# A change to a kernel

A Trainium2 kernel in raw Bass. Each change is traced through the code before it is run; then its result is given, and at the end why.

## The inputs

The reference program's inputs, by name, type and shape:

~~~text
x: float32 [32, 64, 256]
ctx_2048: float32 [32, 64, 256]
g_xattn: float32 [1]
g_ffn: float32 [1]
L0_ffn_router_weight: float32 [64, 256]
L0_ffn_gate_up_proj: float32 [64, 256, 256]
L0_ffn_down_proj: float32 [64, 256, 128]
~~~

## The kernel

This version passes the check below. Parts that the changes do not touch are left out, as marked.

~~~python
from contextlib import ExitStack
import concourse.bass as bass
from concourse import mybir
F32 = mybir.dt.float32
BF16 = mybir.dt.bfloat16
F32R = mybir.dt.float32r
I32 = mybir.dt.int32
U16 = mybir.dt.uint16
ALU = mybir.AluOpType
ACT = mybir.ActivationFunctionType
AX_X = mybir.AxisListType.X
P = 128
D = 256
B, S = 32, 64
TOK = B * S
N_HEAD = 8
HR = S // N_HEAD
TILES = TOK // P
HPT = P // HR
G = 4
J = HPT // G
GROUPS = HPT // 2
MT = D // P
# ... lines 24 to 27 left out
E = 64
I = 128
K8 = 8
CAP = TOK + P
MAIN = 320
ROWS_J = (P, P, MAIN - 2 * P)
NJ = len(ROWS_J)
DEST = D
ROW = DEST + E // 2
DUMMY = E * CAP
SLOTS = 8
WS = 4
# ... lines 40 to 42 left out
YS = 4
# ... lines 44 to 46 left out
PW = 3
XS = 4
TAB_OPS = 21
TAB_N = 2 * NO + E + 1
class Turn:
    def __init__(self, b):
        self.b = b
    def tile(self, d):
        return self.b + d
    def slot(self, d):
        return (self.b + d) % PW
    def count(self, d, per_tile, extra):
        return (self.b + d) * per_tile + extra
    def slot_count(self, d, per_use, extra=0):
        return ((self.b + d) // PW + 1) * per_use + extra
    def row_slot(self, d):
        return (self.b + d) % XS
    def row_slot_count(self, d, per_use):
        return ((self.b + d) // XS + 1) * per_use
    def has(self, d):
        return 0 <= self.b + d < TILES
def need(eng, sem, value):
    if isinstance(value, int) and value <= 0:
        return
    eng.wait_ge(sem, value)
PARTS = 2
QK = PARTS * PARTS * HR
MAXR = 2 * QK
ROWS_K = MAXR + PARTS * GROUPS
def head(u, j):
# ... lines 77 to 83 stand in the diff
            return ctx.enter_context(nc.sbuf_tensor(name, shape, dt))
        def sem(name):
            return ctx.enter_context(nc.semaphore(name))
        q_scr = nc.dram_tensor("q_scr", [PW, PARTS, HR, HPT * D], F32, kind="Internal").ap()
        k_scr = nc.dram_tensor("k_scr", [PW, PARTS, HR, HPT * D], F32, kind="Internal").ap()
        x_rows = nc.dram_tensor("x_rows", [DUMMY + P, ROW], F32, kind="Internal").ap()
        y_rows = nc.dram_tensor("y_rows", [TOK * K8 + P, D], F32, kind="Internal").ap()
        X = sb("X", [P, TILES, D])
# ... lines 92 to 95 left out
        V = sb("V", [P, PW, MT, VW])
# ... lines 97 to 100 left out
        O2 = sb("O2", [P, 2 * D])
        RD = sb("RD", [P, MT * HPT])
        N = sb("N", [P, MT, HR, HPT])
# ... lines 104 to 107 left out
        MV2 = sb("MV2", [P, PW, 2])
        RS2 = sb("RS2", [P, PW, 2])
        XN2 = sb("XN2", [P, XS, ROW])
        XT2 = sb("XT2", [P, PW, D])
        RW = sb("RW", [P, MT, E])
        NM = sb("NM", [P, PW, 1])
        EX = sb("EX", [P, PW, E])
        SE = sb("SE", [P, PW, 1])
# ... lines 116 to 119 left out
        MASK = sb("MASK", [P, PW, E], BF16)
        SEEN = sb("SEEN", [P, PW, E], BF16)
        SL = sb("SL", [P, PW, E])
# ... lines 123 to 125 left out
        TG = sb("TG", [P, 2])
        GIN = sb("GIN", [P, 2])
        IDENT = sb("IDENT", [P, P])
        UPPER = sb("UPPER", [P, P], BF16)
        ONES = sb("ONES", [P, P], BF16)
# ... lines 131 to 134 left out
        BASE1 = sb("BASE1", [P, E])
# ... lines 136 to 160 left out
        def exps(at, n, d):
            return EXPS[:, at:at + n * d].rearrange("p (n d) -> p n d", d=d)
# ... lines 163 to 165 left out
        Y = exps(2 * MT * MAIN + 4 * MAIN, 2 * YS, D).rearrange("p (b j) d -> p b j d", j=2)
        Y3 = exps(2 * MT * MAIN + 4 * MAIN + 2 * YS * D, 2, D)
        with ExitStack() as attention:
            QC = attention.enter_context(nc.sbuf_tensor("QC", [P, PW, GROUPS, D], F32R))
            KP = attention.enter_context(nc.sbuf_tensor("KP", [P, PW, HPT, D], F32R))
        with ExitStack() as experts:
            XE = experts.enter_context(nc.sbuf_tensor("XE", [P, SLOTS, 2, ROW], F32))
            X3 = experts.enter_context(nc.sbuf_tensor("X3", [P, SLOTS // 2, ROW], F32))
            WP = experts.enter_context(nc.sbuf_tensor("WP", [P, WS, PARTS, WCOLS], F32R))
            XTP = experts.enter_context(nc.sbuf_tensor("XTP", [P, 2, PARTS, MT, 2 * MAIN], F32R))
            HP = experts.enter_context(nc.sbuf_tensor("HP", [P, 2, PARTS, MAIN], F32R))
            experts.enter_context(nc.sbuf_tensor("GAP", [P, P], F32))
            W = experts.enter_context(nc.sbuf_tensor("W", [P, SLOTS, WCOLS], F32))
        ACC = sb("ACC", [P, AS, K8, D])
        OT = sb("OT", [P, FS, D])
        SC = ctx.enter_context(nc.psum_tensor("SC", [P, 2, 2, 512], F32))
        ST = ctx.enter_context(nc.psum_tensor("ST", [P, 3, 512], F32))
        OX = ctx.enter_context(nc.psum_tensor("OX", [P, 512], F32))
        MISC = ST[:, 2, :]
        MISC_MAX = MISC[MAXR:ROWS_K, 0:D]
        MISC_MAX4 = bass.AP(MISC_MAX.tensor, MISC_MAX.offset, [list(MISC_MAX.ap[0]), [0, GROUPS // 2], [1, D]])
        MISC_E = MISC[:, D:D + E]
# ... lines 188 to 193 stand in the diff
        x_in = [sem(f"x_in{n}") for n in range(4)]
        gates_in = sem("gates_in")
        router_in = sem("router_in")
# ... lines 197 to 218 left out
        max_done = sem("max_done")
        max_split = sem("max_split")
        max_put = sem("max_put")
# ... lines 222 to 227 stand in the diff
        o_copied = sem("o_copied")
        o_turned = sem("o_turned")
        inverted = sem("inverted")
        weighed = sem("weighed")
        att = sem("att")
        rstd2 = sem("rstd2")
        bias2 = sem("bias2")
        norm2 = sem("norm2")
        xt_copied = sem("xt_copied")
        route = sem("route")
        rexp = sem("rexp")
        place = sem("place")
# ... lines 240 to 299 left out
            at = j * P if n % 2 == 0 else (j * P + ROWS_J[2]) % MAIN
            return slice(at, at + ROWS_J[j])
        def more(i, n):
# ... lines 303 to 310 stand in the diff
            xt = x.rearrange("(t p) d -> p t d", p=P)
            sp.dma_start(KR[:, 0], keys[0]).then_inc(kr_in[0], 16)
            sp.dma_start(X[:, 0:2, :], xt[:, 0:2, :]).then_inc(x_in[0], 16)
# ... lines 314 to 328 left out
            def q_read(T, d):
# ... lines 330 to 332 left out
                for j in range(2):
                    for c in range(2):
                        to = QK * j + QK // 2 * c
                        sp.dma_start(QC[to:to + QK // 2, s].bitcast(F32).rearrange("r (p g) d -> r p (g d)", p=2),
                                     strips(q_scr, s, j)).then_inc(q_in[s], 16)
            def k_read(T, d):
# ... lines 339 to 341 left out
                for j in range(2):
                    for at, of, n in ((0, 0, 2 * HR), (2 * HR, HR, HR), (3 * HR, 0, HR)):
                        to = QK * j + at
# ... lines 345 to 356 left out
            sp.dma_start(RW[:, :, :], rwt.rearrange("(k p) e -> p k e", p=P)).then_inc(router_in, 16)
            def load_weights(i, n):
                e = i * SLOTS + n
                sp.dma_start(W[:, n, :], wexp[bass.ds(e, 1)].rearrange("a p c -> (a p) c")).then_inc(w_in[n], 16)
            def turn(T):
# ... lines 362 to 368 left out
                if T.b in (0, 2):
                    a, b = (4, 8) if T.b == 0 else (8, TILES)
                    sp.dma_start(X[:, a:b, :], xt[:, a:b, :]).then_inc(x_in[2 + T.b // 2], 16)
                if T.has(1):
                    s1 = T.slot(1)
                    need(sp, pv_done, T.count(-1, J, 0))
                    sp.dma_start(V[:, s1], vals[T.tile(1)]).then_inc(v_in[s1], 16)
# ... lines 376 to 385 stand in the diff
                sp.wait_ge(k_in[n], 6 * uses)
                sp.wait_ge(q_in[n], 4 * uses)
                sp.wait_ge(v_in[n], uses)
                sp.wait_ge(k_out[n], uses)
                sp.wait_ge(q_out[n], uses)
            sp.wait_ge(st_done, HPT * TILES)
            def load_rows(i, n):
                e = i * SLOTS + n
                count = sp.value_load(TAB[0:1, bass.ds(e + 2 * NO, 1)], min_val=0, max_val=TOK)
                def rows(behind, m):
                    at = e * CAP + (count - behind) * (count > behind) if behind else e * CAP + count
                    return x_rows[bass.ds(sp.snap(at).with_bounds(min_val=0, max_val=DUMMY - P), m), :]
                sp.dma_start(XE[:, n, 0, :], rows(0, P)).then_inc(xe_in[n], 16)
                sp.dma_start(XE[:, n, 1, :], rows(P, P)).then_inc(xe_in[n], 16)
                sp.dma_start(X3[half(n), n // 2, :], rows(P + ROWS_J[2], ROWS_J[2])).then_inc(x3_in[n // 2], 16)
            for n in range(XS):
                sp.wait_ge(dispatched[n], 16 * K8 * len(range(n, TILES, XS)))
# ... lines 403 to 431 left out
            for h in range(FS // 2):
                sp.wait_ge(stored[h], 16 * TILES // FS)
        @block.gpsimd
        def _(pool):
            nc.gpsimd.memset(IDENT[:, :], 0.0).then_inc(pool_const, 1)
            nc.gpsimd.memset(UPPER[:, :], 1.0).then_inc(pool_const, 1)
            nc.gpsimd.memset(ONES[:, :], 1.0).then_inc(pool_const, 1)
# ... lines 439 to 442 left out
            nc.gpsimd.iota(ROWS8_I[:, :].rearrange("p (t k) -> p t k", k=K8), pattern=[[P * K8, TILES], [1, K8]], base=0,
                           channel_multiplier=K8).then_inc(pool_const, 1)
# ... lines 445 to 462 left out
            def fill(n):
                if n < E // 4:
                    to = bass.AP(x_rows.tensor, 4 * n * CAP * ROW, [[2 * ROW, P // 2], [CAP * ROW, 4], [1, 2 * ROW]])
                    of = bass.AP(FILL[:, :, :].tensor, 0, [[2 * ROW, P // 2], [0, 4], [1, 2 * ROW]])
                    return pool.dma_start(to, of).then_inc(filled, 16)
                return pool.dma_start(x_rows[DUMMY:DUMMY + P, :], FILL[:, 0, :]).then_inc(filled, 16)
            def deviation(T, d, mv, rs, ready, per_tile, done):
                s = T.slot(d)
                need(pool, ready, T.count(d, per_tile, per_tile))
                nc.gpsimd.tensor_tensor(rs[:, s, 0:1], mv[:, s, 1:2], NHALF[:, :], ALU.pow).then_inc(done, 1)
# ... lines 473 to 479 left out
            def fills(T, k):
                n = 2 * T.b + k if T.b < TWO_FILLS else T.b + TWO_FILLS
                if n < FILLS and (k == 0 or T.b < TWO_FILLS):
                    pool.wait_ge(scored, UNITS * T.b + 4 * k + 1)
                    fill(n)
            def keep(T):
                if T.has(-5):
                    need(pool, ranked, T.count(-5, 1, 1))
                    nc.gpsimd.tensor_copy(GOES[:, T.b - 5], XN2[:, T.row_slot(-5), DEST:ROW].bitcast(U16)).then_inc(kept, 1)
            def dispatch(T, a, b):
                if T.has(-5):
                    rows = T.row_slot(-5)
                    if a == 0:
# ... lines 493 to 499 stand in the diff
            for n in range(2):
                deviation(Turn(0), n, MV1, RS1, ln1, 3, rstd1)
                key_low(Turn(0), n)
# ... lines 503 to 508 left out
            def turn(T):
                if T.has(2):
                    deviation(T, 2, MV1, RS1, ln1, 3, rstd1)
                if T.has(2):
                    key_low(T, 2)
                if T.has(-3):
                    deviation(T, -3, MV2, RS2, att, 4, rstd2)
                fills(T, 0)
                dispatch(T, 0, 3)
                fills(T, 1)
# ... lines 519 to 524 stand in the diff
                e = i * SLOTS + n
                hold(pool, POOL_H, indexed, e * 2 + 2)
                for j in range(2):
                    hold(pool, POOL_H, y_weighted, e * NJ + (j + 1))
                    if j and more(i, n + 4):
                        hold(pool, POOL_H, xt_high, e + 5)
                    pool.indirect_dma_start(
                        y_rows, bass.IndirectOffsetOnAxis(ap=IDXE[:, n % YS, j:j + 1], axis=0),
                        Y[:, n % YS, j, :], None, bounds_check=TOK * K8 - 1, oob_is_err=False).then_inc(sent[n % YS], 16)
                if n % 2:
# ... lines 535 to 537 left out
                    pool.indirect_dma_start(
                        y_rows, bass.IndirectOffsetOnAxis(ap=IDX3[:, n // 2 % 2, :], axis=0),
                        Y3[:, n // 2 % 2, :], None, bounds_check=TOK * K8 - 1, oob_is_err=False).then_inc(sent3[n // 2 % 2], 16)
# ... lines 541 to 547 left out
            with pool.If(over > 0):
                pool.sem_inc(o_free, 1)
                with pool.Fori(0, NO) as i:
                    hold(pool, POOL_H, o_weighted, i * 2 + 2)
                    pool.indirect_dma_start(
                        y_rows, bass.IndirectOffsetOnAxis(ap=IDXO[:, :], axis=0),
                        Y[:, 0, 0, :], None, bounds_check=TOK * K8 - 1, oob_is_err=False).then_inc(o_added, 16)
# ... lines 555 to 557 left out
        def _(dve):
            nc.vector.memset(SEEN[:, 0, :], 0.0).then_inc(dve_const, 1)
            nc.vector.memset(ONESF[:, :], 1.0).then_inc(dve_const, 1)
            nc.vector.memset(MXR[:, :, :, 0:MAXR].bitcast(F32), 0.0).then_inc(dve_const, 1)
            def bias(T, d, mv, rs, ready, done):
                s = T.slot(d)
                need(dve, ready, T.count(d, 1, 1))
                nc.vector.tensor_scalar(rs[:, s, 1:2], mv[:, s, 0:1], rs[:, s, 0:1], -1.0, ALU.mult, ALU.mult
                                        ).then_inc(done, 1)
            def ln1_stats(T, d):
# ... lines 568 to 576 left out
                nc.vector.tensor_scalar(MV1[:, s, 1:2], MV1[:, s, 1:2], EPS, None, ALU.add).then_inc(ln1, 1)
# ... lines 578 to 584 left out
            def take_max(T, u):
                need(dve, scored, T.count(0, UNITS, u + 1))
                nc.vector.tensor_reduce(MX[:, u // 4].rearrange("p r (j g) -> p j r g", j=2)[:, :, :, group(u) % 4],
                                        SC[:, u % 2, :, :].rearrange("p j (r n) -> p j r n", r=MT),
                                        axis=AX_X, op=ALU.max, negate=True).then_inc(max_done, 1)
            def split_max(T, h):
                need(dve, misc_a if h else misc_b, T.count(0, 1, 0))
                need(dve, max_done, T.count(0, UNITS, 4 * h + 4))
                nc.vector.tensor_copy(MXS[:, h, :, 0], MX[:, h]).then_inc(max_split, 1)
                need(dve, max_split, T.count(0, 4, 2 * h + 1))
                nc.vector.tensor_tensor(MXS[:, h, :, 1], MX[:, h], MXS[:, h, :, 0].bitcast(F32), ALU.subtract
# ... lines 596 to 603 stand in the diff
            def ln2(T):
                s = T.slot(-3)
                need(dve, att, T.count(-3, 4, 2))
                nc.vector.bn_aggr(MV2[:, s], ST2[:, s]).then_inc(att, 1)
                need(dve, att, T.count(-3, 4, 3))
                nc.vector.tensor_scalar(MV2[:, s, 1:2], MV2[:, s, 1:2], EPS, None, ALU.add).then_inc(att, 1)
            def weigh(T):
                heads = OX[:, :].rearrange("p (g w) -> p g w", w=32)[:, :, 0:2 * VC].rearrange("p g (b c) -> p g b c", c=VC)
                need(dve, o_turned, T.count(-2, 1, 1))
                nc.vector.reciprocal(RD[:, :].rearrange("p (g b) -> p g b", b=2), heads[:, :, :, HR]).then_inc(inverted, 1)
                need(dve, inverted, T.count(-2, 1, 1))
                for r in range(MT):
                    inv = RD[:, r * HPT:(r + 1) * HPT]
                    nc.vector.tensor_tensor(N[:, r].rearrange("p c (g b) -> p g b c", b=2), heads[:, r * GROUPS:(r + 1) * GROUPS, :, 0:HR],
                                            bass.AP(inv.tensor, inv.offset, [list(inv.ap[0]), [2, GROUPS], [1, 2], [0, HR]]),
# ... lines 619 to 630 stand in the diff
                nc.vector.tensor_tensor(SLM[:, s], SL[:, s], MASK[:, s], ALU.mult).then_inc(place, 1)
                need(dve, place, T.count(-5, 4, 2))
                nc.vector.max(S8[:, s], SLM[:, s]).then_inc(place, 1)
                need(dve, place, T.count(-5, 4, 3))
                nc.vector.tensor_scalar(IDX[:, T.row_slot(-5)], S8[:, s], -1.0, None, ALU.add).then_inc(place, 1)
            def route_rest(T):
                s = T.slot(-4)
                need(dve, rexp, T.count(-4, 1, 1))
                nc.vector.reciprocal(RSE[:, s], SE[:, s]).then_inc(route, 1)
                need(dve, route, T.count(-4, 8, 2))
                nc.vector.tensor_scalar(PR[:, s], EX[:, s], RSE[:, s], None, ALU.mult).then_inc(route, 1)
                hold(dve, DVE_H, route, T.count(-4, 8, 3))
                nc.vector.max(TOP[:, s], PR[:, s]).then_inc(route, 1)
                hold(dve, DVE_H, route, T.count(-4, 8, 4))
                nc.vector.match_replace(REST[:, s], TOP[:, s], PR[:, s], -1.0).then_inc(route, 1)
                need(dve, route, T.count(-4, 8, 5))
                nc.vector.tensor_scalar(MASK[:, s], REST[:, s], 0.0, None, ALU.is_lt).then_inc(route, 1)
                need(dve, route, T.count(-4, 8, 6))
                nc.vector.tensor_tensor(PRM[:, T.b - 4], PR[:, s], MASK[:, s], ALU.mult).then_inc(route, 1)
                nc.vector.tensor_tensor(SEEN[:, T.slot(-3)], SEEN[:, s], MASK[:, s], ALU.add).then_inc(route, 1)
                if T.has(-4 - XS):
                    need(dve, kept, T.count(-4 - XS, 1, 1))
                nc.vector.tensor_tensor_scan(XN2[:, T.row_slot(-4), DEST:ROW].bitcast(U16), ONES[:, 0:E], MASK[:, s],
                                             BEFORE[:, T.b - 4:T.b - 3], ALU.mult, ALU.add).then_inc(ranked, 1)
            FIRST_PICKS = 2 * (TILES * K8 // 2 - (E - 2 * SLOTS))
            def order_weight(t, at):
                if not (isinstance(at, int) and at == 0):
                    need(dve, picked, at)
                nc.vector.scalar_tensor_tensor(
                    out=PICK[:, :], in0=GOES[:, bass.ds(t, 1), :].rearrange("p a e -> p (a e)"),
                    scalar=ROWS8[:, bass.ds(at, 1)], in1=PRM[:, bass.ds(t, 1), :].rearrange("p a e -> p (a e)"),
                    op0=ALU.is_equal, op1=ALU.mult, accum_out=W8[:, bass.ds(at, 1)]).then_inc(picked, 1)
            def x_at(T, d):
                at = T.tile(d)
                return X[:, at, :]
# ... lines 666 to 679 left out
            nc.vector.tensor_copy(BASE1[:, :], IOTI[:, :]).then_inc(dve_const, 1)
            nc.vector.tensor_copy(NI[:, :], NI_I[:, :]).then_inc(dve_const, 1)
            nc.vector.tensor_copy(EI[:, :], EI_I[:, :]).then_inc(dve_const, 1)
            nc.vector.tensor_copy(ROWS8[:, :], ROWS8_I[:, :]).then_inc(dve_const, 1)
            dve.wait_ge(dve_const, 7)
            nc.vector.tensor_scalar(BEFORE[:, :], ROWS8[:, :].rearrange("p (t k) -> p t k", k=K8)[:, :, 0], -1.0, None, ALU.add
# ... lines 686 to 691 stand in the diff
                if T.has(2):
                    bias(T, 2, MV1, RS1, rstd1, bias1)
                if T.has(-3):
                    residual(T)
                if T.has(0):
                    take_max(T, 1)
                if T.has(-3):
                    ln2(T)
# ... lines 700 to 711 left out
                if T.has(-2):
                    weigh(T)
                if T.has(0):
                    take_max(T, 4)
                if T.has(-4):
                    route_rest(T)
# ... lines 718 to 723 stand in the diff
                    take_max(T, 7)
                    split_max(T, 1)
# ... lines 726 to 731 stand in the diff
                ins.then_inc(tab_dve, 1)
                if not last:
                    dve.wait_ge(tab_dve, n_tab[0])
            dve.wait_ge(tab_pe, 1)
            tab(nc.vector.tensor_copy(CNT[:, 0:1], SC[0:E, 0, 0, 0:1]))
            tab(nc.vector.tensor_scalar(CNT[:, 7:8], CNT[:, 0:1], float(MAIN), None, ALU.max))
            tab(nc.vector.tensor_scalar(CNI[:, 0:1], CNT[:, 7:8], float(P - 1 - MAIN), None, ALU.add))
# ... lines 739 to 760 left out
            for at in range(FIRST_PICKS):
                if at % K8 == 0:
                    dve.wait_ge(kept, at // K8 + 1)
                    dve.wait_ge(route, 8 * (at // K8) + 7)
# ... lines 765 to 834 left out
            dve.wait_ge(picked, TILES * K8)
            nc.vector.tensor_scalar(W8[:, :], W8[:, :], TG[:, 1:2], None, ALU.mult).then_inc(gated, 1)
# ... lines 837 to 850 left out
        def _(act):
            act.wait_ge(gates_in, 32)
            nc.scalar.activation(TG[:, :], GIN[:, :], ACT.Tanh).then_inc(tanh_done, 1)
            def x_at(T, d):
                at = T.tile(d)
                return X[:, at, :]
            def key_high(T, d):
# ... lines 858 to 861 left out
                nc.scalar.copy(KS[:, s, 0], KR[:, s]).then_inc(k_high, 1)
# ... lines 863 to 869 left out
            def q_high(T, d):
# ... lines 871 to 874 left out
                nc.scalar.copy(QS[:, s, 0], XN[:, s]).then_inc(norm1, 1)
            def normalise2(T):
                s, rows = T.slot(-3), T.row_slot(-3)
                if T.has(-3 - XS):
                    need(act, dispatched[rows], T.row_slot_count(-3 - XS, 16 * K8))
                need(act, bias2, T.count(-3, 1, 1))
                nc.scalar.activation(XN2[:, rows, 0:D], x_at(T, -3), ACT.Identity, scale=RS2[:, s, 0:1],
                                     bias=RS2[:, s, 1:2]).then_inc(norm2, 1)
            def put_max(T, d, h):
                if T.tile(d) == 0 and not h:
                    act.wait_ge(q_zero, 1)
                need(act, misc_a if h else misc_b, T.count(0, 1, 0 if h else 1))
                if h and T.has(-4):
                    need(act, route, T.count(-4, 8, 1))
                if h and T.has(-5):
# ... lines 890 to 895 stand in the diff
                    h = HPT * (T.b - 1) + n
                    if n % 4 == 0:
                        need(act, pv_done, T.count(-1, J, n // 4 - EXP_RING // 4 + 1))
                    need(act, st_done, T.count(-1, HPT, n + 1))
                    nc.scalar.activation(PE_T[:, h % EXP_RING, :], ST[:, j, :], ACT.Exp, scale=SCALE).then_inc(exp_done, 1)
            for n in range(2):
                key_high(Turn(0), n)
                normalise1(Turn(0), n)
                q_high(Turn(0), n)
# ... lines 905 to 907 left out
                        bass.AP(of.tensor, of.offset, [list(of.ap[0]), [0, 2], [1, GROUPS], [0, D]]))
            act.wait_ge(pool_const, 17)
            for n in range(1, PW):
                nc.scalar.copy(*select(n)).then_inc(k_select_act, 1)
            def turn(T):
                for u in range(UNITS):
                    if T.has(-1):
                        exps(T, u)
# ... lines 916 to 934 stand in the diff
                        normalise1(T, 2)
                    if u == 5:
# ... lines 937 to 948 stand in the diff
                e, b = i * SLOTS + n, n % 2
                if not (isinstance(i, int) and e < 4):
                    need(act, gu_ps, e - 2 - b)
                need(act, xt_ps, e + 1)
                at = turned(n)
                nc.scalar.copy(XTP[:, n // 2 % 2, 0, :, at], XP[:, :, 0:at.stop - at.start]).then_inc(xt_high, 1)
            def high_weights(i, n):
# ... lines 956 to 959 left out
                nc.scalar.copy(WP[:, w, 0], W[:, n % SLOTS, :]).then_inc(w_high, 1)
# ... lines 961 to 966 left out
            def high_hidden(i, n):
# ... lines 968 to 971 left out
                nc.scalar.copy(HP[:, b, 0], HT[:, b, :]).then_inc(h_high, 1)
            def weighted(i, n):
                e, b = i * SLOTS + n, n % 2
                need(act, y_ps, e + 1)
                for j in range(NJ):
# ... lines 977 to 979 left out
                    to = Y[:, n % YS, j, :] if j < 2 else Y3[r, n // 2 % 2, :]
                    nc.scalar.copy(to, YP[j][0:ROWS_J[j]]).then_inc(y_weighted, 1)
# ... lines 982 to 1013 left out
        def _(pe):
            pe.wait_ge(pool_const, 17)
            pe.wait_ge(dve_const, 7)
            def first_scores(T, u):
                s0 = T.slot(0)
                if T.has(0):
# ... lines 1020 to 1023 left out
                    for r in range(MT):
                        for j in range(2):
                            rows = slice(QK * j, QK * (j + 1))
                            mm = nc.tensor.matmul(SC[:, u % 2, j, r * D:(r + 1) * D],
                                                  QC[rows, s0, group(u), r * P:(r + 1) * P], KP[rows, s0, head(u, j), :],
                                                  start=True, stop=True)
                    mm.then_inc(scored, 1)
            def second_scores(T, u):
                s1 = T.slot(-1)
                if T.has(-1):
                    if u == 0 and T.b == 1:
                        pe.wait_ge(k_zero, 2)
                        pe.wait_ge(q_zero, 1)
                        pe.wait_ge(k_select, 1)
                        pe.wait_ge(k_select_act, PW - 1)
                    if u % 4 == 0:
                        need(pe, max_put, T.count(-1, 2, u // 4 + 1))
                    for j in range(2):
                        need(pe, exp_done, T.count(-1, HPT, 2 * u + j - 1))
                        for r in range(MT):
                            mm = nc.tensor.matmul(ST[:, j, r * D:(r + 1) * D], KP[:, s1, head(u, j), r * P:(r + 1) * P],
                                                  QC[:, s1, group(u), :], start=True, stop=True)
                        mm.then_inc(st_done, 1)
            def sums(T, d, k):
                s = T.slot(d)
                if k == 0:
                    need(pe, v_in[s], T.slot_count(d, 16))
                    need(pe, weighed, T.count(d, 2, 0))
                need(pe, exp_done, T.count(d, HPT, 4 * k + 4))
                p, b = divmod(k, 2)
                for r in range(MT):
                    for u in (2 * k, 2 * k + 1):
                        for j in range(2):
                            n, g, h = head(u, j), 2 * j + u % 2, HPT * (T.b + d) + 2 * u + j
                            at = n // 2 * 3 * VC + b * VC
                            mm = nc.tensor.matmul(OX[32 * g:32 * g + 32, p * D:(p + 1) * D], V[:, s, r, at:at + 32],
                                                  PE_T[:, h % EXP_RING, r * D:(r + 1) * D],
                                                  start=(r == 0 and b == 0), stop=(r == 1 and b == 1))
                mm.then_inc(pv_done, 1)
            def turn_sums(T):
                need(pe, o_copied, T.count(-2, 1, 1))
                for r in range(MT):
                    for p in range(2):
                        at = r * D + p * P
                        mm = nc.tensor.transpose(OX[:, at:at + P], O2[:, p * D + r * P:p * D + (r + 1) * P], IDENT[:, :])
                mm.then_inc(o_turned, 1)
            def max_rows(T, h):
# ... lines 1071 to 1076 stand in the diff
                if T.has(-1):
                    need(pe, max_put, T.count(-1, 2, 1))
                if T.has(-3):
                    need(pe, att, T.count(-3, 4, 1))
                if T.has(-4):
                    need(pe, xt_copied, T.count(-4, 1, 1))
                if T.has(-1):
# ... lines 1084 to 1100 stand in the diff
                    return
                if T.has(-1):
                    need(pe, max_put, T.count(-1, 2, 2))
                if T.has(-4):
                    need(pe, rexp, T.count(-4, 1, 1))
                if T.has(-5):
                    need(pe, place, T.count(-5, 4, 1))
                if T.has(0):
# ... lines 1109 to 1129 stand in the diff
                        first_scores(T, u)
                        first_scores(T, u + 1)
                    second_scores(T, u)
                    if u == 0 and T.has(-2):
                        sums(T, -2, 3)
                    if u == 1:
                        ma(T)
                    if u == 2 and T.has(-2):
# ... lines 1138 to 1148 stand in the diff
            nc.tensor.matmul(SC[0:E, 0, 0, 0:1], SEEN[:, last], ONES[:, 0:1], start=True, stop=True
                             ).then_inc(tab_pe, 1)
            pe.wait_ge(tab_dve, 6)
            nc.tensor.matmul(SC[0:E, 0, 1, 0:1], UPPER[0:E, 0:E], NTB[:, :], start=True, stop=True
                             ).then_inc(tab_pe, 1)
            pe.wait_ge(tab_dve, TAB_OPS - 3)
            nc.tensor.matmul(SC[0:1, 1, 0, 0:TAB_N], ONESF[:, 0:1], TB[:, :], start=True, stop=True
# ... lines 1156 to 1158 left out
            def rows_t(i, n):
# ... lines 1160 to 1165 left out
                for k in range(MT):
                    for j in range(2):
                        mm = nc.tensor.transpose(XP[:, k, j * P:(j + 1) * P], XE[:, s, j, k * P:(k + 1) * P], IDENT[:, :])
                    if n % 2 == 0:
                        mm = nc.tensor.transpose(XP[:, k, 2 * P:3 * P], X3[:, s // 2, k * P:(k + 1) * P], IDENT[:, :])
                mm.then_inc(xt_ps, 1)
            def gate_up(i, n):
# ... lines 1173 to 1177 left out
                for c in range(2):
                    steps = [(k, a) for k in range(MT) for a in PRODUCTS]
                    for at, (k, (wa, xa)) in enumerate(steps):
                        mm = nc.tensor.matmul(GU[:, b, c, :],
                                              WP[:, n % WS, wa, k * 2 * I + c * I:k * 2 * I + (c + 1) * I],
                                              XTP[:, n // 2 % 2, xa, k, own(n)], start=(at == 0), stop=(at == len(steps) - 1))
                mm.then_inc(gu_ps, 1)
            def down(i, n):
# ... lines 1186 to 1189 left out
                for j in range(NJ):
                    for at, (ha, wa) in enumerate(PRODUCTS):
                        mm = nc.tensor.matmul(YP[j][0:ROWS_J[j]], HP[:, b, ha, chunk(n, j)], WP[:, n % WS, wa, 4 * I:],
                                              start=(at == 0), stop=(at == len(PRODUCTS) - 1))
                mm.then_inc(y_ps, 1)
# ... lines 1195 to 1210 left out
            with pe.If(over > 0):
                with pe.Fori(0, NO) as i:
                    need(pe, o_loaded, i * 32 + 32)
                    for k in range(MT):
                        mm = nc.tensor.transpose(XP[:, k, 0:P], XE[:, 0, 0, k * P:(k + 1) * P], IDENT[:, :])
                    mm.then_inc(o_xt_ps, 1)
                    need(pe, o_xet, i + 1)
                    for c in range(2):
                        for k in range(MT):
                            mm = nc.tensor.matmul(GU[:, 0, c, 0:P], W[:, 0, k * 2 * I + c * I:k * 2 * I + (c + 1) * I],
# ... lines 1221 to 1224 left out
def kernel(x, ctx_2048, g_xattn, g_ffn, L0_ffn_router_weight, L0_ffn_gate_up_proj, L0_ffn_down_proj):
# ... lines 1226 to 1231 left out
    rows = tiles(x).reshape(TOK, D)
# ... lines 1233 to 1258 left out
~~~

## The check

Each version is built for the chip and then run in the instruction-level simulator with its race detector on. The run must end, and the outputs must be finite and agree with the reference within bounds. A version can fail by a data race, a semaphore race, a deadlock, NaN or inf, wrong values, a read of memory that it has not written, or a refusal by the build. The simulator fills memory that was never written with NaN and refuses most reads of bytes that still belong to an earlier tile. The race detector takes semaphore waits and drains, with what follows from them, as order. Queue order serves between TensorE's matmuls and transposes, except in the row-tile case below; on another engine it does not order a compute instruction's write after an earlier compute instruction's read, whatever the distance. It also counts as data races, when nothing orders them, two engines on one PSUM bank and 32-partition quadrant, reads included; two matmuls from different row tiles of one tiling mode into one bank and quadrant; and two Pool instructions in which different Q7 cores both read or both write the same 16 partitions, the cores being counted from each operand's start partition. A wait on an engine's compute instruction covers its earlier compute instructions. Most reads of SBUF or PSUM bytes last written under another tensor's name are refused, padding included.

## Change 1, to the kernel above

~~~diff
--- before.py
+++ after.py
@@ -77,7 +77,6 @@
     return 8 * (u // 4) + 4 * j + 2 * (u % 2) + u // 2 % 2
 def group(u):
     return 4 * (u // 4) + 2 * (u % 2) + u // 2 % 2
-LAST = 5
 def build(nc, x, keys, vals, g_attn, g_ffn, rwt, wexp, out, debug=None):
     with ExitStack() as ctx:
         def sb(name, shape, dt=F32):
@@ -188,6 +187,10 @@
         MISC_POS = MISC[:, D + E:D + 2 * E]
         MISC_XT = MISC[:, D:2 * D]
         MISC_O = MISC[:, 0:D]
+        END_XT = SC[:, 0, 0, 0:D]
+        END_E = SC[:, 0, 1, 0:E]
+        END_POS = SC[:, 1, 0, 0:E]
+        END_O = SC[:, 1, 1, 0:D]
         XP = ST[:, 0:MT, :]
         GU = SC[:, :, :, 0:MAIN]
         YP = [ST[:, 2, 0:D], ST[:, 2, D:2 * D], OX[:, 0:D]]
@@ -222,6 +225,10 @@
         misc_a = sem("misc_a")
         misc_b = sem("misc_b")
         misc_c = sem("misc_c")
+        end_xt = sem("end_xt")
+        end_logits = sem("end_logits")
+        end_pos = sem("end_pos")
+        end_o = sem("end_o")
         st_done = sem("st_done")
         exp_done = sem("exp_done")
         pv_done = sem("pv_done")
@@ -303,8 +310,21 @@
             return not isinstance(i, int) or i * SLOTS + n < E
         UNITS = HPT // 2
         def turns(body):
-            for t in range(TILES + LAST):
+            for t in range(TILES):
                 body(Turn(t))
+        XT_T, LOGITS_T, POS_T, O_T = TILES - 3, TILES - 4, TILES - 5, TILES - 2
+        def e_ps(t):
+            return MISC_E if t <= LOGITS_T else END_E
+        def pos_ps(t):
+            return MISC_POS if t <= POS_T else END_POS
+        def xt_ready(t):
+            return (misc_b, t + 4) if t < XT_T else (end_xt, t - XT_T + 1)
+        def logits_ready(t):
+            return (misc_a, t + 4) if t < LOGITS_T else (end_logits, t - LOGITS_T + 1)
+        def pos_ready(t):
+            return (misc_a, t + 5) if t < POS_T else (end_pos, t - POS_T + 1)
+        def o_ready(t):
+            return (misc_c, t + 1) if t < O_T else (end_o, t - O_T + 1)
         block = ctx.enter_context(nc.Block())
         @block.sync
         def _(sp):
@@ -376,10 +396,9 @@
                 if T.has(2):
                     k_write(T, 2)
                     q_write(T, 2)
-                if T.b == TILES:
-                    for n in range(SLOTS):
-                        load_weights(0, n)
             turns(turn)
+            for n in range(SLOTS):
+                load_weights(0, n)
             for n in range(PW):
                 uses = 16 * len(range(n, TILES, PW))
                 sp.wait_ge(kr_in[n], uses)
@@ -493,7 +512,7 @@
                         need(pool, ranked, T.count(-5, 1, 1))
                         hold(pool, POOL_H, place, T.count(-5, 4, 4))
                     for k in range(a, b):
-                        if k in (2, 4, 6) and T.has(-1):
+                        if k in (2, 4, 6) and T.has(-1) and T.b < TILES - 1:
                             need(pool, st_done, T.count(-1, HPT, 4 + 2 * k))
                         pool.indirect_dma_start(x_rows, bass.IndirectOffsetOnAxis(ap=IDX[:, rows, k:k + 1], axis=0),
                                                 XN2[:, rows, :], None).then_inc(dispatched[rows], 16)
@@ -519,6 +538,18 @@
                 dispatch(T, 3, 8)
                 keep(T)
             turns(turn)
+            def end(t, before=0, d=0):
+                T = Turn(t + 5)
+                dispatch(T, 0, before)
+                if d:
+                    deviation(Turn(d + 3), -3, MV2, RS2, att, 4, rstd2)
+                dispatch(T, before, K8)
+                keep(T)
+            end(TILES - 5, 2, TILES - 3)
+            end(TILES - 4, 2, TILES - 2)
+            end(TILES - 3, 4, TILES - 1)
+            end(TILES - 2)
+            end(TILES - 1)
             pool.wait_ge(tab_dve, TAB_OPS)
             over = pool.value_load(TAB[0:1, TAB_N - 1:TAB_N], min_val=0, max_val=NO)
             def send(i, n):
@@ -596,8 +627,8 @@
                                         ).then_inc(max_split, 1)
             def residual(T):
                 s = T.slot(-3)
-                need(dve, misc_c, T.count(-3, 1, 1))
-                nc.vector.scalar_tensor_tensor(out=x_at(T, -3), in0=MISC_O, scalar=TG[:, 0:1], in1=x_at(T, -3),
+                need(dve, *o_ready(T.b - 3))
+                nc.vector.scalar_tensor_tensor(out=x_at(T, -3), in0=MISC_O if T.b - 3 < O_T else END_O, scalar=TG[:, 0:1], in1=x_at(T, -3),
                                                op0=ALU.mult, op1=ALU.add).then_inc(att, 1)
                 need(dve, att, T.count(-3, 4, 1))
                 nc.vector.bn_stats(ST2[:, s], x_at(T, -3)).then_inc(att, 1)
@@ -619,12 +650,12 @@
                                             ALU.mult).then_inc(weighed, 1)
             def positions(T):
                 s = T.slot(-5)
-                need(dve, misc_a, T.count(0, 1, 0))
-                nc.vector.tensor_tensor(SL[:, s], MISC_POS, BASE1[:, :], ALU.add).then_inc(place, 1)
+                need(dve, *pos_ready(T.b - 5))
+                nc.vector.tensor_tensor(SL[:, s], pos_ps(T.b - 5), BASE1[:, :], ALU.add).then_inc(place, 1)
             def largest(T):
                 s = T.slot(-4)
-                need(dve, misc_a, T.count(0, 1, 0))
-                nc.vector.tensor_reduce(NM[:, s], MISC_E, axis=AX_X, op=ALU.max, negate=True).then_inc(route, 1)
+                need(dve, *logits_ready(T.b - 4))
+                nc.vector.tensor_reduce(NM[:, s], e_ps(T.b - 4), axis=AX_X, op=ALU.max, negate=True).then_inc(route, 1)
             def indices_of(T):
                 s = T.slot(-5)
                 need(dve, place, T.count(-5, 4, 1))
@@ -686,6 +717,14 @@
                                     ).then_inc(dve_const, 1)
             dve.wait_ge(dve_const, 8)
             dve.wait_ge(tanh_done, 1)
+            def placed(t):
+                positions(Turn(t + 5))
+                indices_of(Turn(t + 5))
+            def attended(t):
+                residual(Turn(t + 3))
+                ln2(Turn(t + 3))
+            def scaled(t):
+                bias(Turn(t + 3), -3, MV2, RS2, rstd2, bias2)
             def turn(T):
                 if T.has(0):
                     take_max(T, 0)
@@ -718,6 +757,8 @@
                 if T.has(0):
                     take_max(T, 5)
                     take_max(T, 6)
+                if T.b == TILES - 1:
+                    placed(TILES - 5)
                 if T.has(3):
                     ln1_stats(T, 3)
                 if T.has(0):
@@ -726,6 +767,27 @@
                 if T.has(2):
                     q_low(T, 2)
             turns(turn)
+            t = TILES - 4
+            largest(Turn(t + 4))
+            attended(t + 1)
+            route_rest(Turn(t + 4))
+            scaled(t + 1)
+            placed(t)
+            weigh(Turn(t + 2 + 2))
+            attended(t + 2)
+            largest(Turn(t + 1 + 4))
+            route_rest(Turn(t + 1 + 4))
+            placed(t + 1)
+            scaled(t + 2)
+            largest(Turn(t + 2 + 4))
+            weigh(Turn(t + 3 + 2))
+            attended(t + 3)
+            route_rest(Turn(t + 2 + 4))
+            scaled(t + 3)
+            placed(t + 2)
+            largest(Turn(t + 3 + 4))
+            route_rest(Turn(t + 3 + 4))
+            placed(t + 3)
             n_tab = [0]
             def tab(ins, last=False):
                 n_tab[0] += 1
@@ -890,6 +952,19 @@
                     need(act, place, T.count(-5, 4, 1))
                 nc.scalar.copy(QC[MAXR:ROWS_K, T.slot(d), GROUPS // 2 * h:GROUPS // 2 * (h + 1), :], MISC_MAX4
                                ).then_inc(max_put, 1)
+            def turned_sums(T):
+                need(act, o_turned, T.count(-2, 1, 0))
+                need(act, pv_done, T.count(-2, J, J))
+                nc.scalar.copy(O2[:, :], OX[:, :]).then_inc(o_copied, 1)
+            def shares(T):
+                s = T.slot(-4)
+                need(act, route, T.count(-4, 8, 1))
+                if T.has(-5) and T.b < TILES:
+                    need(act, place, T.count(-5, 4, 1))
+                nc.scalar.activation(EX[:, s], e_ps(T.b - 4), ACT.Exp, bias=NM[:, s], accum_out=SE[:, s]).then_inc(rexp, 1)
+            def copy_xt(T):
+                need(act, *xt_ready(T.b - 3))
+                nc.scalar.copy(XT2[:, T.slot(-3)], MISC_XT if T.b - 3 < XT_T else END_XT).then_inc(xt_copied, 1)
             def exps(T, u):
                 for j in range(2):
                     n = 2 * u + j
@@ -916,19 +991,12 @@
                     if u == 0 and T.has(2):
                         key_high(T, 2)
                     if u == 1 and T.has(-2):
-                        need(act, o_turned, T.count(-2, 1, 0))
-                        need(act, pv_done, T.count(-2, J, J))
-                        nc.scalar.copy(O2[:, :], OX[:, :]).then_inc(o_copied, 1)
+                        turned_sums(T)
                     if u == 2:
                         if T.has(-1):
                             put_max(T, -1, 1)
                         if T.has(-4):
-                            s = T.slot(-4)
-                            need(act, route, T.count(-4, 8, 1))
-                            if T.has(-5):
-                                need(act, place, T.count(-5, 4, 1))
-                            nc.scalar.activation(EX[:, s], MISC_E, ACT.Exp, bias=NM[:, s],
-                                                 accum_out=SE[:, s]).then_inc(rexp, 1)
+                            shares(T)
                     if u == 3 and T.has(-3):
                         normalise2(T)
                     if u == 4 and T.has(2):
@@ -937,12 +1005,32 @@
                         if T.has(0):
                             put_max(T, 0, 0)
                         if T.has(-3):
-                            s = T.slot(-3)
-                            need(act, misc_b, T.count(0, 1, 1))
-                            nc.scalar.copy(XT2[:, s], MISC_XT).then_inc(xt_copied, 1)
+                            copy_xt(T)
                     if u == 6 and T.has(2):
                         q_high(T, 2)
             turns(turn)
+            t, T = TILES - 4, Turn(TILES)
+            exps(T, 0)
+            shares(Turn(t + 4))
+            normalise2(Turn(t + 1 + 3))
+            exps(T, 1)
+            turned_sums(Turn(t + 2 + 2))
+            put_max(T, -1, 1)
+            exps(T, 2)
+            copy_xt(Turn(t + 1 + 3))
+            exps(T, 3)
+            exps(T, 4)
+            shares(Turn(t + 1 + 4))
+            exps(T, 5)
+            exps(T, 6)
+            normalise2(Turn(t + 2 + 3))
+            exps(T, 7)
+            copy_xt(Turn(t + 2 + 3))
+            turned_sums(Turn(t + 3 + 2))
+            shares(Turn(t + 2 + 4))
+            normalise2(Turn(t + 3 + 3))
+            copy_xt(Turn(t + 3 + 3))
+            shares(Turn(t + 3 + 4))
             act.wait_ge(tab_dve, TAB_OPS)
             over = act.value_load(TAB[0:1, TAB_N - 1:TAB_N], min_val=0, max_val=NO)
             def high_rows(i, n):
@@ -1071,6 +1159,26 @@
                 for r in range(MT):
                     mm = nc.tensor.transpose(MISC[0:ROWS_K, r * P:(r + 1) * P], MXR[:, h, r].bitcast(F32), IDENT[:, :])
                 return mm
+            def logits(T):
+                s, to = T.slot(-4), e_ps(T.b - 4)
+                for k in range(MT):
+                    mm = nc.tensor.matmul(to, XT2[:, s, k * P:(k + 1) * P], RW[:, k, :], start=(k == 0), stop=(k == MT - 1))
+                return mm
+            def before_it(T):
+                s, to = T.slot(-5), pos_ps(T.b - 5)
+                need(pe, route, T.count(-5, 8, 8))
+                nc.tensor.matmul(to, UPPER[:, :], MASK[:, s], start=True, stop=False)
+                return nc.tensor.matmul(to, ONES[:, :], SEEN[:, s], start=False, stop=True)
+            def turned_rows(T, to):
+                need(pe, norm2, T.count(-3, 1, 1))
+                for k in range(MT):
+                    mm = nc.tensor.transpose(to[:, k * P:(k + 1) * P], XN2[:, T.row_slot(-3), k * P:(k + 1) * P], IDENT[:, :])
+                return mm
+            def outputs(T, to):
+                need(pe, weighed, T.count(-2, 2, 2))
+                for r in range(MT):
+                    mm = nc.tensor.transpose(to[:, r * P:(r + 1) * P], N[:, r].rearrange("p c n -> p (c n)"), IDENT[:, :])
+                return mm
             def ma(T):
                 if not (T.has(-1) or T.has(-4) or T.has(-5)):
                     return
@@ -1084,17 +1192,11 @@
                     need(pe, max_split, T.count(-1, 4, 4))
                     mm = max_rows(T, 1)
                 if T.has(-4):
-                    s = T.slot(-4)
                     if T.b == 4:
                         pe.wait_ge(router_in, 16)
-                    for k in range(MT):
-                        mm = nc.tensor.matmul(MISC_E, XT2[:, s, k * P:(k + 1) * P], RW[:, k, :],
-                                              start=(k == 0), stop=(k == MT - 1))
+                    mm = logits(T)
                 if T.has(-5):
-                    s = T.slot(-5)
-                    need(pe, route, T.count(-5, 8, 8))
-                    nc.tensor.matmul(MISC_POS, UPPER[:, :], MASK[:, s], start=True, stop=False)
-                    mm = nc.tensor.matmul(MISC_POS, ONES[:, :], SEEN[:, s], start=False, stop=True)
+                    mm = before_it(T)
                 mm.then_inc(misc_a, 1)
             def mb(T):
                 if not (T.has(0) or T.has(-3)):
@@ -1109,21 +1211,14 @@
                     need(pe, max_split, T.count(0, 4, 2))
                     mm = max_rows(T, 0)
                 if T.has(-3):
-                    rows = T.row_slot(-3)
-                    need(pe, norm2, T.count(-3, 1, 1))
-                    for k in range(MT):
-                        mm = nc.tensor.transpose(MISC_XT[:, k * P:(k + 1) * P], XN2[:, rows, k * P:(k + 1) * P],
-                                                 IDENT[:, :])
+                    mm = turned_rows(T, MISC_XT)
                 mm.then_inc(misc_b, 1)
             def mc(T):
                 if T.has(0):
                     need(pe, max_put, T.count(0, 2, 1))
                 if T.has(-3):
                     need(pe, xt_copied, T.count(-3, 1, 1))
-                need(pe, weighed, T.count(-2, 2, 2))
-                for r in range(MT):
-                    mm = nc.tensor.transpose(MISC_O[:, r * P:(r + 1) * P], N[:, r].rearrange("p c n -> p (c n)"), IDENT[:, :])
-                mm.then_inc(misc_c, 1)
+                outputs(T, MISC_O).then_inc(misc_c, 1)
             def turn(T):
                 for u in range(UNITS):
                     if u % 2 == 0:
@@ -1138,11 +1233,63 @@
                         turn_sums(T)
                     if u == 4:
                         mb(T)
+                    if u == 6 and T.b == TILES - 1:
+                        need(pe, xt_copied, TILES - 3)
+                        need(pe, rexp, TILES - 4)
+                        need(pe, place, 4 * (TILES - 6) + 1)
+                        before_it(Turn(T.b + 1)).then_inc(end_pos, 1)
+                        logits(Turn(T.b + 1)).then_inc(end_logits, 1)
                     if u in (4, 6, 7) and T.has(-1):
                         sums(T, -1, (4, 6, 7).index(u))
                     if u == 7 and T.has(-2):
                         mc(T)
             turns(turn)
+            def end_before(t):
+                need(pe, place, 4 * (t - 1) + 1)
+                before_it(Turn(t + 5)).then_inc(end_pos, 1)
+            def end_logits_of(t):
+                need(pe, xt_copied, t + 1)
+                need(pe, rexp, t)
+                logits(Turn(t + 4)).then_inc(end_logits, 1)
+            def end_rows(t):
+                need(pe, xt_copied, t)
+                turned_rows(Turn(t + 3), END_XT).then_inc(end_xt, 1)
+            def end_outputs(t):
+                need(pe, att, 4 * (t - 1) + 1)
+                outputs(Turn(t + 2), END_O).then_inc(end_o, 1)
+            t, T = TILES - 4, Turn(TILES)
+            second_scores(T, 0)
+            sums(T, -2, 3)
+            need(pe, max_put, T.count(-1, 2, 1))
+            need(pe, att, 4 * (TILES - 3) + 1)
+            need(pe, max_split, T.count(-1, 4, 4))
+            max_rows(T, 1).then_inc(misc_a, 1)
+            need(pe, max_done, UNITS * TILES)
+            second_scores(T, 1)
+            end_before(t)
+            second_scores(T, 2)
+            end_rows(t + 1)
+            turn_sums(Turn(t + 2 + 2))
+            second_scores(T, 3)
+            end_outputs(t + 2)
+            end_logits_of(t + 1)
+            second_scores(T, 4)
+            sums(T, -1, 0)
+            second_scores(T, 5)
+            end_before(t + 1)
+            second_scores(T, 6)
+            sums(T, -1, 1)
+            second_scores(T, 7)
+            sums(T, -1, 2)
+            end_rows(t + 2)
+            sums(Turn(t + 3 + 2), -2, 3)
+            end_logits_of(t + 2)
+            turn_sums(Turn(t + 3 + 2))
+            end_outputs(t + 3)
+            end_before(t + 2)
+            end_rows(t + 3)
+            end_logits_of(t + 3)
+            end_before(t + 3)
             last = TILES % PW
             pe.wait_ge(route, 8 * TILES)
             pe.wait_ge(place, 4 * TILES)
~~~

### Trace

1. Hunks in order.
 - `LAST` is removed.
 - `END_XT`, `END_E`, `END_POS`, `END_O` are views of SC's four banks.
 - Semaphores `end_xt`, `end_logits`, `end_pos`, `end_o` are added.
 - `turns` runs t = 0..TILES-1. The selectors `e_ps`, `pos_ps` and the `*_ready` helpers are added.
 - SP: the weight loads move after the turns.
 - Pool: dispatch drops its `st_done` wait in turn TILES-1, and `end(...)` calls drain tiles 11..15.
 - DVE: `residual`, `positions` and `largest` use the selectors; `placed(TILES - 5)` enters the last turn; a straight-line drain follows.
 - ACT: `turned_sums`, `shares` and `copy_xt` are factored out; a drain is added.
 - PE: `logits`, `before_it`, `turned_rows` and `outputs` are factored out; a block at `u == 6` of the last turn writes positions and logits; a drain is added.

2. Constants. TOK = 32*64 = 2048, so TILES = 16. XT_T = 13, LOGITS_T = 12, POS_T = 11, O_T = 14. `MISC = ST[:, 2, :]` is 512 fp32, one 2 KiB bank. `MISC_O`/`MISC[.., 0:D]` is columns 0..255, `MISC_E` 256..319, `MISC_POS` 320..383, and `MISC_XT` 256..511. QK = 32, MAXR = 64, ROWS_K = 64 + 16 = 80, so `max_rows` writes partitions 0..79, which are quadrants 0 to 2. SC[:, a, j, :] is one bank for each (a, j), so the four END views lie in four different banks.

3. SP and dropped ranges. Turns 16..20 did nothing with `T.has(0)`, `T.has(1)` or `T.has(2)`, so the loads of the loop end as before. `load_weights(0, n)` formerly ran in turn 16, after nothing else; it still follows every turn. W's overlap with attention buffers depends on omitted allocation lines.

4. Counts of the selectors. `logits_ready(11)` gives (misc_a, 15). `ma` returns early in turn 0, so its first increment is in turn 1 and turn 15 makes it 15; tile 11's logits are in turn 15. `pos_ready(10)` gives (misc_a, 15), also turn 15. `xt_ready(12)` gives (misc_b, 16), and turn 15's `mb` is the 16th. `o_ready(13)` gives (misc_c, 14), because `mc` starts in turn 2 and turn 15 is the 14th. These agree with their producers.

5. The new PE block at T.b = 15, u = 6. It waits `need(pe, xt_copied, TILES - 3)` = 13, `need(pe, rexp, TILES - 4)` = 12 and `need(pe, place, 4 * (TILES - 6) + 1)` = 41. Does the bank stand free before the first write? `xt_copied` 13 is ACT's `copy_xt` of tile 12 at u = 5, which follows `put_max(T, 0, 0)`, so both ACT reads are covered. `rexp` 12 covers `shares` of tile 11, and `place` 41 covers `positions` of tile 10. DVE's `residual` of tile 12 was covered when `ma` waited `att`. The bank is free at the first matmul.

6. After that first write, two instructions follow in sequence:
 `before_it(Turn(T.b + 1)).then_inc(end_pos, 1)`
 `logits(Turn(T.b + 1)).then_inc(end_logits, 1)`.
 For Turn(16), `before_it` writes `pos_ps(11)`; 11 <= 11 gives `MISC_POS`. `logits` writes `e_ps(12)`; 12 <= 12 gives `MISC_E`. Both are in ST's bank 2 on all 128 partitions.

7. Who reads after `end_pos`? DVE runs `if T.b == TILES - 1: placed(TILES - 5)`, that is `positions(Turn(16))`. `pos_ready(11)`: 11 < 11 is false, so the wait is (end_pos, 1). The read is `nc.vector.tensor_tensor(SL[:, s], pos_ps(T.b - 5), BASE1...)` from `MISC_POS`.
 Can the logits matmuls run during that read? `end_pos` reaches 1 when the second positions matmul completes. The two logits matmuls come after it on PE's queue. `logits` contains no `need`, and none stands between the two calls. DVE waits on no `end_logits` before `positions`; that wait comes in `largest(Turn(16))`, later. So PE's writes of columns 256..319 and DVE's read of columns 320..383 are unordered in one bank and in every quadrant. The Trainium skill's PSUM page says that a different address in the same bank and quadrant still collides and that guarding is by bank × quadrant. The old `ma` issued logits first and positions second under a single `misc_a` increment, so this gap is new. Finding: a PSUM bank race.

8. Is the reader late enough by another dependency? DVE reaches `placed` after `take_max(T, 6)`, whose `scored` wait is satisfied by first scores issued before the block. Nothing there follows the logits. The race stands independently of timing.

9. The start of the drain. PE's `max_rows(T, 1)` waits `max_put` 31, `att` 4*13+1 = 53 and `max_split` 64, then writes MISC partitions 0..79. `att` 53 is `residual` of tile 13, which follows `largest` on DVE, so both those DVE reads are covered. ACT's `shares(Turn(16))` reads `e_ps(12)` = `MISC_E` after `route` 97. `max_put` 31 is the put before `shares`, and no `rexp` 13 wait precedes `max_rows`. So this ACT read and that PE write are also unordered in one bank.

10. A third pair. DVE's `largest(Turn(16))` gives `route` 97 and releases `shares`. DVE then goes on to `attended(13)`, whose `residual` reads `MISC_O` (13 < 14) after `misc_c` 14, which turn 15 already supplied. ACT reads `MISC_E` while DVE reads `MISC_O` in the same bank, and the check counts reads against reads.

11. END banks. The first END write is `end_before(12)` into SC[:, 1, 0]. `need(pe, max_done, UNITS * TILES)` = 128 precedes it and covers every `take_max` of SC. The regions sit in separate banks, so positions, logits, rows and outputs there do not meet. `end_rows(13)` needs `xt_copied` 13 and `norm2` 14. `end_outputs(14)` needs `att` 53 and `weighed` 30. `end_logits_of(13)` needs `xt_copied` 14 and `rexp` 13. These hold.

12. Could a deadlock come before? At turn 15, `before_it` needs `route` 96 from `route_rest` of tile 11, which precedes `placed` on DVE, and `rexp` 12 and `xt_copied` 13 come from ACT at u = 2 and u = 5. DVE's wait on `end_pos` therefore resolves. In the drain, `exps(T, 0)` pairs with `second_scores(T, 0)`, `shares` with `largest`, and `turned_sums(Turn(16))` with `o_turned` 14 and `sums(T, -2, 3)`. No cycle shows.

13. New operands: the END views are fp32 PSUM, written by PE and read by ACT or DVE, one PSUM input per DVE instruction. No SBUF is added, so the build has no visible reason to refuse.

14. Weighing: three unordered same-bank pairs are found, in steps 7, 9 and 10. The earliest is `logits` writing `MISC_E` against DVE's `positions` reading `MISC_POS` in turn 15, with no wait on any schedule. No build fault, hang or stale read precedes it on the printed lines. The forecast is that the race detector reports a data race on the MISC bank.

Verdict before the run: it fails with a data race (chance of passing: 5 in 100).

### Result

The version failed with a data race.

~~~text
PsumBankConflict: PSUM bank conflict (core 0): DVE READ(ST) and the earlier PE WRITE(ST) both use PSUM bank 6, partitions 0-31, and nothing orders them: the earlier instruction is PE instruction #1664 and engine DVE is only synchronized with PE instructions through #1662.
Prior Instruction I-8810 :  PE Matmult out=[dt.float32@ST_set+1280:[[1536, 128], [1, 64]]] in=[dt.float32@RW_set+64:[[128, 128], [1, 64]], dt.float32@XT2_set+128:[[768, 128], [1, 128]]] start_tensor_calc=False stop_tensor_calc=True tile_size=(128, 128) tile_position=(0, 0)  update:S[end_logits]++1
Current Instruction I-3676 : DVE TensorTensor wait:S[end_pos]>=1 out=[dt.float32@SL_set+128:[[192, 128], [1, 64]]] in=[dt.float32@ST_set+1344:[[1536, 128], [1, 64]], dt.float32@BASE1_set:[[64, 128], [1, 64]]] op=AluOpType.add  update:S[place]++1
~~~

## Trying a fix

Step 7 found this fault: PE #1664 is `logits` into `MISC_E`; DVE's `end_pos` wait reaches only #1662. Moving tile 12's logits to `END_E` also cures steps 9 and 10. `mc` likewise overwrites the bank without awaiting `place` 45, so it needs that wait.

~~~diff
--- before.py
+++ after.py
@@ -315,5 +315,5 @@
         XT_T, LOGITS_T, POS_T, O_T = TILES - 3, TILES - 4, TILES - 5, TILES - 2
         def e_ps(t):
-            return MISC_E if t <= LOGITS_T else END_E
+            return MISC_E if t < LOGITS_T else END_E
         def pos_ps(t):
             return MISC_POS if t <= POS_T else END_POS
@@ -1219,4 +1219,6 @@
                 if T.has(-3):
                     need(pe, xt_copied, T.count(-3, 1, 1))
+                if T.b == TILES - 1:
+                    need(pe, place, 4 * (TILES - 5) + 1)
                 outputs(T, MISC_O).then_inc(misc_c, 1)
             def turn(T):
@@ -1239,4 +1241,5 @@
                         need(pe, place, 4 * (TILES - 6) + 1)
                         before_it(Turn(T.b + 1)).then_inc(end_pos, 1)
+                        need(pe, max_done, UNITS * TILES - 1)
                         logits(Turn(T.b + 1)).then_inc(end_logits, 1)
                     if u in (4, 6, 7) and T.has(-1):
~~~

Tile 12's logits go to SC[:, 0, 1], free once `max_done` 127 covers `take_max(T, 6)`; `take_max(T, 7)` reads other banks. `mc` follows `positions` of tile 11 through `place` 45. Neither wait closes a cycle: unit 6's scores are issued before the first, `end_pos` before the second. `largest`, `shares` and `residual` then use separate banks. The remaining risk lies in left-out lines, such as W's placement beside the attention buffers. Chance of passing: 83 in 100.

The patched version passed the check.

The run confirms that the three hunks together pass; no hunk was tested alone, and the patched version was not run on a chip. The patch cures the fault: `MISC_E` no longer receives tile 12's logits, and `mc` follows `positions` of tile 11. It adds two waits: those logits await `take_max(T, 6)`, and `mc` awaits `place` 45. Tile 12's logits stay in turn 15. Not all three readers got separate banks: `largest` and `shares` of tile 12 both read the bank of `END_E`, and `route` 97 orders them; only `residual` reads another bank. The forecast also leaves W's placement to left-out lines, but the allocations of `QC`, `KP` and the buffers up to `W` are printed; the definition of `WCOLS` is not.

## Why change 1 failed

The rule that decides the case is bank and quadrant, whatever the columns. It stands in the check and on the Trainium skill's PSUM page. In the old kernel `ma` issued logits before positions under one `misc_a` increment, so the reader's wait covered both.

A chip would go wrong too if the accesses overlap: the PSUM page gives an error notification, status 1004 and mostly wrong data for the reader. Not run.

The trace in hindsight. The forecast was right. Step 7 decided it, and the message names that pair.

The result settles that the pair of step 7 is met first. The pairs of steps 9 and 10 were not reported, but the code bears them out, and the patched version has neither: `shares(Turn(16))` reads `END_E` there, while `max_rows` writes and `residual` reads the MISC bank.

The trace left out two more pairs: in the failing version `mc` of turn 15 writes `MISC_O` after `max_put` 31, `xt_copied` 13 and `weighed` 28, none of which covers DVE's `positions` of tile 11 or `largest` of tile 12. In the patched version `place` 45 covers the first, and `largest` reads another bank.

Step 11 holds for the failing version; in the patched version the first END write is the logits of tile 12 in turn 15.

Step 3 is wrong to call the allocation lines omitted: `QC` and `KP` are printed, and so are the buffers from `XE` to `W`. What it does lack is the definition of `WCOLS` and parts of the SP turn.

To carry over. When one semaphore over several PE writes to a PSUM bank is split into one per write, check each reader on another engine against every write to the same bank and 32-partition quadrant, whatever the columns: either the reader's wait covers the write, or the write waits for the reader. Reads by two engines need an order too.
